# A change to a kernel

A Trainium2 kernel in raw Bass. Each change is traced through the code before it is run; then its result is given, and at the end why.

## The inputs

From the reference program:

~~~python
kernel_name = 'mk_metaformer_d2_conv_nchw128_67af74'
~~~

The reference program's inputs, by name, type and shape:

~~~text
x: float32 [4, 128, 128, 128]
L0_conv_w_off: float32 [18, 128, 3, 3]
L0_conv_w_conv: float32 [128, 128, 3, 3]
L0_ffn_router_w: float32 [128, 8]
L0_ffn_router_b: float32 [8]
L0_ffn_expert_w: float32 [8, 128, 128]
L0_ffn_expert_b: float32 [8, 128]
L1_conv_alphas: float32 [128, 128]
L1_conv_betas: float32 [128, 128]
L1_ffn_gate_w: float32 [64, 128]
L1_ffn_gate_b: float32 [64]
L1_ffn_weight1: float32 [64, 129, 512]
L1_ffn_weight2: float32 [64, 513, 128]
~~~

## The kernel

This version passes the check below. Parts that the changes do not touch are left out, as marked.

~~~python
from contextlib import ExitStack
import numpy as np
import concourse.bass as bass
from concourse import mybir
F32 = mybir.dt.float32
BF16 = mybir.dt.bfloat16
I32 = mybir.dt.int32
U32 = mybir.dt.uint32
ALU = mybir.AluOpType
ACT = mybir.ActivationFunctionType
AX = mybir.AxisListType
B, C, H, W = 4, 128, 128, 128
NG = B * H // 4
GI = H // 4
PR, PC = 134, 136
PIX = PR * PC
NPART = 120
E0, E1, HID = 8, 64, 512
class Once:
    def __init__(self, e):
        self.e, self.seen = e, {}
    def wait_ge(self, sem, value):
        if value > 0 and self.seen.get(sem.num, 0) < value:
            self.seen[sem.num] = value
            self.e.wait_ge(sem, value)
def retire(nc, sems):
    with nc.Block() as block:
        @block.gpsimd
# ... lines 29 to 45 stand in the diff
            e.wait_ge(centred, 1)
        @block.tensor
        def _(e):
            e.wait_ge(filled, 1)
            e.wait_ge(w_in, 16)
            e.matmul(T[:, :], k["ones"][:, :], k["wraw"][:, :], start=True, stop=True).then_inc(summed, 1)
        @block.sync
        def _(e):
            e.dma_start(k["wraw"][:, :], ins["wof"][:, :]).then_inc(w_in, 16)
            e.dma_start(k["ident"][:, :], ins["ident"][:, :]).then_inc(loaded, 16)
            e.dma_start(k["shift"][:, :, :], ins["shift"][:, :, :]).then_inc(loaded, 16)
# ... lines 57 to 75 stand in the diff
NI, NJ = 8, 8
NHALF = GI + 2
NU_, NWIN = 4, 9
NX, NTN, NYR, NOC = 10, 3, 12, 32
NST, NTP, NWH, NSR = 2, 3, 4, 12
# ... lines 81 to 114 left out
def order_a():
    at = {}
    def put(slot, *stage):
        at.setdefault(slot, []).append(stage)
    t0, samples, steps = 0, {}, {}
    for s in range(-4, NG + 3):
        cs = chunk(s) if 0 <= s < NG else range(0)
        steps[s] = t0
        for h in range(3 if len(cs) else 0):
            samples[t0 + 4 * h] = (quad_of(cs[0]), h)
            if len(cs) > 4:
                samples[t0 + 12 + 2 * h] = (quad_of(cs[4]), h)
        t0 += max(3 * len(cs), 12)
    end = t0
    for s in range(-4, NG + 3):
        t0 = steps[s]
        F, Z, N = s + 4, s + 2, s + 1
# ... lines 132 to 137 stand in the diff
            pairs = len(chunk(N)) // 2
            gap = 12 // pairs
            for i, p in enumerate(range(chunk(N)[0] // 2, chunk(N)[0] // 2 + pairs)):
                t = t0 + gap * i - 3
                put(t, "prod", 2 * p)
                put(t, "prod", 2 * p + 1)
                put(t + 1, "turn_s", 2 * p)
                put(t + gap // 2, "turn_s", 2 * p + 1)
        if 0 <= F < NG:
            put(t0 - 3, "turn", F)
            put(t0 - 1, "stats", F)
            put(t0 + 1, "scale", F)
            put(t0 + 4, "conv", F, 0)
            put(t0 + 8, "conv", F, 1)
            put(t0 + 4, "norm", F, 0)
            put(t0 + 5, "norm", F, 1)
            put(t0 + 6, "norm_out", F)
            put(t0 + 6, "y_out", F, 0)
            put(t0 + 10, "y_out", F, 1)
        if 0 <= Z < NG:
            put(t0 - 1, "zsum", Z)
            put(t0 + 1, "shift", Z)
            put(t0 + 2, "offs", Z)
            put(t0 + 3, "offs_out", Z)
            put(t0 + 4, "reach", Z)
            put(t0 + 3, "place", Z)
            put(t0 + 4, "hats", Z)
            put(t0 + 7, "bend", Z)
            put(t0 + 9, "clip", Z)
        if 0 <= s - 2 < NG:
            for t, slot in enumerate((1, 2, 3, 5, 6, 7, 9, 10, 11)):
                put(t0 + slot, "out", s - 2, t)
# ... lines 170 to 173 left out
    for slot in range(-12, end + 20):
        if slot in samples:
            Q, h = samples[slot]
            while h == 0 and windows < B * NHALF and (windows < NWH or last_quad(windows - NWH) < Q):
# ... lines 178 to 182 left out
def phase_a(nc, ctx, ins, k, xtp, offd, x1d):
    S = lambda name, shape, dt=F32: ctx.enter_context(nc.sbuf_tensor(name, shape, dt))
# ... lines 185 to 188 left out
    zz = S("a_zz", [128, 2, 4, 3, 18])
    on = S("a_on", [128, 2, 4, 18])
# ... lines 191 to 197 left out
    P = lambda name, shape: ctx.enter_context(nc.psum_tensor(name, shape, F32))
    TK = P("a_tk", [128, 4, 128])
    YO = P("a_yo", [128, 512])
    YB = [P("a_yb0", [128, 2, 162]), YO[:, 0:324].rearrange("p (r f) -> p r f", r=2)]
    OF = YO[:, 324:396].rearrange("p (r f) -> p r f", r=4)
    SB = P("a_sb", [128, 4, 512])
    OB = P("a_ob", [128, 512])
    sems = []
    def sem(name):
        sems.append(ctx.enter_context(nc.semaphore("a_" + name)))
# ... lines 208 to 222 stand in the diff
    for h in range(B * NHALF):
        total[h % NWH] += 16 * 4 * len(half_rows(h))
        win_count[h] = total[h % NWH]
    z_count, total = {}, 0
    for G in range(NG):
        total += 2 if G % GI < GI - 1 else 3
        z_count[G] = total
    def tensor(e):
        w = Once(e)
        for o in order:
            if o[0] == "turn":
                G = o[1]
                w.wait_ge(x_in[G % NX], 16 * (G // NX + 1))
                w.wait_ge(mv_ready, G)
                w.wait_ge(normed, 2 * G)
# ... lines 238 to 240 left out
            elif o[0] == "conv":
                _, G, h = o
                w.wait_ge(y_ready, 4 * (G - 1) + 2 * h + 2)
                if h:
                    w.wait_ge(on_ready, min(G - 2, NG - 1) + 1)
                for r in range(2):
                    t = e.matmul(YB[h][:, r, :], xin[:, G % NX, (2 * h + r) * 128:(2 * h + r + 1) * 128],
                                 k["wof"][:, :], start=True, stop=True)
                t.then_inc(convolved, 1)
            elif o[0] == "shift":
                G = o[1]
# ... lines 252 to 258 stand in the diff
            elif o[0] == "sample":
                _, Q, h = o
                m_ = quad(Q)[1]
                for j in range(2):
                    w.wait_ge(win_in[half_of(Q, j) % NWH], win_count[half_of(Q, j)])
                w.wait_ge(filled, 1)
                w.wait_ge(turned_s, quad(Q)[0] + m_)
                w.wait_ge(sr_ready, 3 * Q + h)
# ... lines 267 to 277 left out
            elif o[0] == "out":
                _, G, t_ = o
                w.wait_ge(x1_ready, G)
                w.wait_ge(sr_ready, 3 * quad_of(last_centre(G)) + 3)
                kr, kx = divmod(t_, 3)
# ... lines 283 to 285 left out
                for y, r, m in [(a, 0, m)] + ([(a + m - NSR, m, 4 - m)] if m < 4 else []):
                    rows = sr[:, y * 1152:(y + m) * 1152].rearrange("p (r t x) -> p r t x", r=m, t=9)
                    t = e.matmul(ob[:, r:r + m, :], k["wcv"][:, 3 * (2 - kr) + kx, :], rows[:, :, t_, :],
# ... lines 289 to 291 left out
    def scalar(e):
        w = Once(e)
        for o in order:
            if o[0] == "norm":
# ... lines 296 to 301 left out
                a.then_inc(normed, 1)
            elif o[0] == "norm_out":
                G = o[1]
                b, q = divmod(G, GI)
                dst = xtp[b * PIX + (4 * q + 3) * PC:b * PIX + (4 * q + 7) * PC, :].rearrange(
                    "(r w) c -> w r c", w=PC)[3:131]
                w.wait_ge(normed, 2 * G + 2)
                e.dma_start(dst, tn[:, G % NTN, :, :]).then_inc(tn_out[G % NTN], 16)
            elif o[0] == "offs_out":
                G = o[1]
                w.wait_ge(on_ready, G + 1)
                e.dma_start(offd[:, G * 72:G * 72 + 72],
                            on[:, G % 2, :, :].rearrange("p r f -> p (r f)")).then_inc(on_out[G % 2], 16)
            elif o[0] == "y_out":
                _, G, h = o
                b, q = divmod(G, GI)
                for r in (2 * h, 2 * h + 1):
# ... lines 319 to 323 left out
                    for first, slot, m in runs(b * H + y - 1 + k0, k1 - k0, NYR):
                        kr = first - (b * H + y - 1)
                        d = slot * 162 + kr * 54
                        a = e.activation(yr[:, d:d + 216 * m].rearrange("p (k f) -> p k f", f=216)[:, :, 0:54],
                                         YB[r // 2][:, r % 2, 54 * kr:54 * (kr + m)].rearrange(
# ... lines 329 to 341 stand in the diff
                w.wait_ge(hats_ready, G + 1)
                e.activation(v, v, ACT.Abs).then_inc(bent, 1)
            elif o[0] == "sample":
                _, Q, h = o
                n, m_ = quad(Q)
# ... lines 347 to 356 left out
                for kx in range(3):
                    x = max(0, 12 * h - kx)
                    m = min(31, 12 * h + 11 - kx) + 1 - x
                    for i, ni, kr, nk in parts:
                        d = sr[:, ((R - 2) % NSR + i + kr) * 1152 + kr * 384 + kx * 128 + x:][:, 0:1]
                        v = SB[:, 0, (9 * i + 3 * kr + kx) * 12 + x + kx - 12 * h:][:, 0:1]
                        a = e.copy(bass.AP(d.tensor, d.offset, [list(d.ap[0]), [1152, ni], [1536, nk], [32, 4], [1, m]]),
                                   bass.AP(v.tensor, v.offset, [list(v.ap[0]), [108, ni], [36, nk], [512, 4], [1, m]]))
                a.then_inc(sr_ready, 1)
    def vector(e):
# ... lines 367 to 369 left out
        e.memset(tt[:, :, 2304:2306], 0.0).then_inc(filled, 1)
        for o in order:
            if o[0] == "stats":
                G = o[1]
                w.wait_ge(turned, G + 1)
                w.wait_ge(rs_step, 4 * (G - 1))
                for i in range(4):
                    e.bn_stats(st[:, G % 2, i, :], TK[:, i, :]).then_inc(bn_done, 1)
                for i in range(4):
# ... lines 379 to 384 stand in the diff
                v = on[:, G % 2, :, :].rearrange("p r f -> p (r f)")
                e.tensor_reduce(k["fm"][:, G:G + 1], v, AX.X, ALU.max).then_inc(reached, 1)
                e.tensor_reduce(k["fm"][:, NG + G:NG + G + 1], v, AX.X, ALU.min).then_inc(reached, 1)
            elif o[0] == "clip":
                G = o[1]
                v = hh[:, G % 2, 0:len(chunk(G))].rearrange("p c t i -> p (c t i)")
                w.wait_ge(bent, G + 1)
                e.tensor_scalar(v, v, 1.0, 1.0, ALU.min, ALU.subtract).then_inc(clipped, 1)
            elif o[0] == "prod" and o[1] % 2 == 0:
# ... lines 394 to 397 left out
                w.wait_ge(clipped, G + 1)
                w.wait_ge(turned_s, n + 1 - NST)
                e.tensor_tensor(sx[:, n % NST, :, 0:NI * NJ].rearrange("p t (j i) -> p t j i", j=NJ),
                                hh[:, G % 2, i, :, None, 0:NI].to_broadcast([128, 9, NJ, NI]),
                                hh[:, G % 2, i, :, NI:NI + NJ, None].to_broadcast([128, 9, NJ, NI]),
                                ALU.mult).then_inc(weighed_dve, 1)
            elif o[0] == "turn_s":
                n = o[1]
                Q = quad_of(n)
                w.wait_ge(weighed_pool if n % 2 else weighed_dve, n // 2 + 1)
                w.wait_ge(sampled, 3 * (Q - NTP) + 3)
                e.transpose(tt[:, Q % NTP, 0:2304].rearrange("p (j a t x) -> p a t j x", j=2, a=4, t=9)[:, n - quad(Q)[0]],
                            sx[:, n % NST, :, :].rearrange("p t (j x) -> p t j x", j=2)).then_inc(turned_s, 1)
            elif o[0] == "residual":
# ... lines 412 to 414 left out
                e.tensor_tensor(xo[:, G % 2, :], OB[:, :], xin[:, G % NX, :], ALU.add).then_inc(x1_ready, 1)
    def gpsimd(e):
        w = Once(e)
        for o in order:
            if o[0] == "scale":
                G = o[1]
                i = G % 2
                w.wait_ge(mv_ready, G + 1)
                w.wait_ge(normed, 2 * G - 2)
                w.wait_ge(y_ready, 4 * (G - 1))
                e.tensor_scalar(rs[:, i, 0:4], mv[:, i, :, 1], 1e-6, None, ALU.add).then_inc(rs_step, 1)
# ... lines 426 to 430 left out
                e.tensor_scalar(rs[:, i, 0:4], rs[:, i, 0:4], -1.0, 0.0, ALU.mult, ALU.add).then_inc(rs_step, 1)
            elif o[0] == "prod" and o[1] % 2 == 1:
# ... lines 433 to 436 left out
                w.wait_ge(clipped, G + 1)
                w.wait_ge(turned_s, n + 1 - NST)
# ... lines 439 to 442 left out
            elif o[0] == "zsum":
                G = o[1]
                q = G % GI
                v = yr[:, 4 * G % NYR * 162:(4 * G % NYR + 4) * 162].rearrange("p (r k f) -> p r k f", r=4, k=3)
# ... lines 447 to 453 stand in the diff
                    e.tensor_tensor(z[:, 0:3], v[:, 0:3, 0, :], v[:, 0:3, 1, :], ALU.add).then_inc(z_step, 1)
                    e.tensor_copy(z[:, 3:4], v[:, 3:4, 1, :]).then_inc(z_step, 1)
                w.wait_ge(z_step, n - 1)
                r0 = 1 if q == 0 else 0
                e.tensor_tensor(z[:, r0:4], z[:, r0:4], v[:, r0:4, 2, :], ALU.add).then_inc(z_step, 1)
            elif o[0] == "hats":
                G = o[1]
                cs = chunk(G)
                w.wait_ge(filled, 1)
                w.wait_ge(oc_ready, G + 1)
                if G >= 2:
                    w.wait_ge(weighed_dve, products(chunk(G - 1)[0], 0))
                    w.wait_ge(weighed_pool, products(chunk(G - 1)[0], 1))
                for first, slot, m in runs(cs[0], len(cs), NOC):
                    i = first - cs[0]
                    v = oc[:, slot * 18:(slot + m) * 18].rearrange("p (c t d) -> p c t d", c=m, t=9)
                    e.tensor_tensor(hh[:, G % 2, i:i + m, :, 0:NI], v[:, :, :, 1:2].to_broadcast([128, m, 9, NI]),
                                    k["cx"][:, None, :, :].to_broadcast([128, m, 9, NI]), ALU.add)
                    y = (centre(first)[1] + 3) % 8
                    a = e.tensor_tensor(hh[:, G % 2, i:i + m, :, NI:NI + NJ], v[:, :, :, 0:1].to_broadcast([128, m, 9, NJ]),
                                        k["cy"][:, y:y + m, None, :].to_broadcast([128, m, 9, NJ]), ALU.add)
                a.then_inc(hats_ready, 1)
            elif o[0] == "place":
                G = o[1]
                b, q = divmod(G, GI)
                w.wait_ge(filled, 1)
                w.wait_ge(on_ready, G + 1)
                w.wait_ge(hats_ready, G - 3)
                n0 = b * NCB + 4 * q
                v = on[:, G % 2, :, :].rearrange("p r (k f) -> p r k f", k=3)
# ... lines 484 to 496 left out
                f.then_inc(oc_ready, 1)
    def sync(e):
        w = Once(e)
        for o in order:
            if o[0] == "load":
                G = o[1]
                b, q = divmod(G, GI)
                w.wait_ge(x1_ready, G + 1 - NX)
                e.dma_start(xin[:, G % NX, :],
                            ins["x"][b * 128:(b + 1) * 128, 4 * q * W:4 * q * W + 512]).then_inc(x_in[G % NX], 16)
# ... lines 507 to 512 stand in the diff
                    w.wait_ge(sampled, 3 * last_quad(h - NWH) + 3)
                for y in half_rows(h):
                    for q in range(4):
                        src = bass.AP(xtp.tensor, (b * PIX + (y + 3) * PC + 32 * q) * 128,
# ... lines 517 to 522 stand in the diff
                w.wait_ge(x1_ready, G + 1)
                e.dma_start(x1d[b * 128:(b + 1) * 128, 4 * q * W:4 * q * W + 512],
                            xo[:, G % 2, :]).then_inc(x1_out[G % 2], 16)
        for i in range(NTN):
            w.wait_ge(tn_out[i], 16 * ((NG - i + NTN - 1) // NTN))
        for i in range(2):
            w.wait_ge(on_out[i], 16 * ((NG - i + 1) // 2))
# ... lines 530 to 536 left out
    retire(nc, sems)
def far_flag(nc, ctx, k):
    S = lambda name, shape, dt=F32: ctx.enter_context(nc.sbuf_tensor(name, shape, dt))
    r = S("g_r", [128, 3])
    T = ctx.enter_context(nc.psum_tensor("g_t", [1, 512], F32))
    stepped, row, flagged = (ctx.enter_context(nc.semaphore("g_" + n)) for n in ("stepped", "row", "flagged"))
# ... lines 543 to 572 left out
def far_rows(nc, ins, k, xtp, offd, x1d):
    with ExitStack() as ctx:
        S = lambda name, shape, dt=F32: ctx.enter_context(nc.sbuf_tensor(name, shape, dt))
# ... lines 576 to 583 left out
        started = ctx.enter_context(nc.semaphore("f_started"))
# ... lines 585 to 604 left out
        sems = [ctx.enter_context(nc.semaphore("f_" + n)) for n in names]
        turned, stepped, indexed, summed, evicted, convolved, added, off_in, x_in, row_out = sems[:10]
        got = sems[10:]
        def row(b, y):
            with nc.Block() as block:
# ... lines 610 to 619 left out
                def _(e):
                    e.wait_ge(summed, 36)
# ... lines 622 to 637 left out
                def _(e):
# ... lines 639 to 652 left out
                    e.tensor_scalar(fr[:, 0], fr[:, 1], -1.0, 1.0, ALU.mult, ALU.add).then_inc(stepped, 1)
                    e.tensor_tensor(ps[:, :, :], fl[:, :, :], ct[:, :, :], ALU.add).then_inc(stepped, 1)
# ... lines 655 to 660 left out
                    e.scalar_tensor_tensor(out=xf[:, 0, :], in0=ps[:, :, 0], scalar=float(PC), in1=ps[:, :, 1],
                                           op0=ALU.mult, op1=ALU.add).then_inc(stepped, 1)
                    e.wait_ge(stepped, 11)
                    e.tensor_scalar(xf[:, 0, :], xf[:, 0, :], bb[:, 0:1], None, ALU.add).then_inc(stepped, 1)
                    e.wait_ge(stepped, 12)
                    for j, o in ((1, 1), (2, PC), (3, PC + 1)):
                        e.tensor_scalar(xf[:, j, :], xf[:, 0, :], float(o), None, ALU.add).then_inc(stepped, 1)
# ... lines 668 to 672 left out
                    e.tensor_scalar(ct[:, :, 0:1], ct[:, :, 0:1], 1.0, None, ALU.add).then_inc(stepped, 1)
# ... lines 674 to 676 left out
                    for t_ in range(9):
                        e.tensor_scalar(g[:, t_, 0, :], g[:, t_, 0, :], wt[:, 0, t_:t_ + 1], None,
                                        ALU.mult).then_inc(summed, 1)
                        for j in range(1, 4):
                            e.wait_ge(summed, 4 * t_ + j)
                            e.scalar_tensor_tensor(out=g[:, t_, 0, :], in0=g[:, t_, j, :],
                                                   scalar=wt[:, j, t_:t_ + 1], in1=g[:, t_, 0, :],
                                                   op0=ALU.mult, op1=ALU.add).then_inc(summed, 1)
                    e.wait_ge(convolved, 1)
                    e.wait_ge(x_in, 16)
                    e.tensor_tensor(xo[:, :], PO[:, 0:128], xr[:, :], ALU.add).then_inc(added, 1)
# ... lines 688 to 721 left out
NX1, NPB, NPT, NPC = 9, 3, 4, 2
# ... lines 723 to 728 left out
NCH, EC, NW, AHEAD = 8, 8, 8, 4
# ... lines 730 to 757 left out
    for G in range(NG):
# ... lines 759 to 775 left out
def phase_bc(nc, ctx, ins, k, x1d, x2d, x3d, pd):
    S = lambda name, shape, dt=F32: ctx.enter_context(nc.sbuf_tensor(name, shape, dt))
    ew = S("b_ew", [128, 8, 128]); iw = S("b_iw", [128, 136]); ebm = S("b_ebm", [128, 128])
    rb = S("b_rb", [128, 8]); al = S("b_al", [128, 128]); gw = S("b_gw", [128, 2, 128]); gb = S("b_gb", [128, 1])
    rev = S("b_rev", [128, 128])
    P = k["pw"][:, 0:NPB * 4096].rearrange("p (n r e x) -> p n r e x", n=NPB, r=4, e=8)
# ... lines 782 to 794 left out
    PS = lambda name, shape: ctx.enter_context(nc.psum_tensor(name, shape, F32))
    RD = PS("b_rd", [128, 2, 2, 256])
    ZE = [PS("b_z0", [128, 4, 128]), PS("b_z1", [128, 4, 128])]
    T2, T3, ZC, X = PS("b_t2", [128, 4, 128]), PS("b_t3", [128, 512]), PS("b_zc", [128, 4, 128]), PS("b_x", [128, 512])
    ident = k["ident"]
    sem = lambda n: ctx.enter_context(nc.semaphore("b_" + n))
    w_in, const_in, summed_w, centred, collected = (
        sem(n) for n in ("w_in", "const_in", "summed_w", "centred", "collected"))
    read, p_turned, mixed, turned2, scale_turned, filtered, turned3, gated = (
        sem(n) for n in ("read", "p_turned", "mixed", "turned2", "scale_turned", "filtered", "turned3", "gated"))
    lr_ready, nm_ready, exp_ready, x_free, xa_ready, placed, tn3_ready, tnT3_ready, summed = (
        sem(n) for n in ("lr_ready", "nm_ready", "exp_ready", "x_free", "xa_ready", "placed", "tn3_ready", "tnT3_ready", "summed"))
    cleared, stats1, stats2, stats3, r_step, lm_ready, w_step, p_ready, z_ready, x2_ready, x3_ready, \
        top_ready, best_ready = (sem(n) for n in (
            "cleared", "stats1", "stats2", "stats3", "r_step", "lm_ready", "w_step", "p_ready", "z_ready",
            "x2_ready", "x3_ready", "top_ready", "best_ready"))
    s_step, scaled = sem("s_step"), sem("scaled")
    x1_in = [sem(f"x1_in{i}") for i in range(NX1)]
    p_out = [sem(f"p_out{i}") for i in range(NPT)]
    P_in = [sem(f"P_in{i}") for i in range(NPB)]
    pb_in = [sem(f"pb_in{i}") for i in range(NPC)]
    x2_out = [sem(f"x2_out{i}") for i in range(3)]
    x2_in = [sem(f"x2_in{i}") for i in range(3)]
    x3_out = [sem(f"x3_out{i}") for i in range(3)]
    order = order_b()
# ... lines 820 to 829 left out
    def tensor(e):
        w = Once(e)
        w.wait_ge(w_in, 16 * 4)
        for j in range(2):
            e.matmul(ZE[j][:, :, :], k["ones"][:, :], ew[:, 4 * j:4 * j + 4, :], start=True, stop=True)
# ... lines 835 to 838 left out
        w.wait_ge(centred, 5)
        for o in order:
# ... lines 841 to 853 left out
                e.transpose(X[:, 0:128], pp[:, u, :], ident[:, :]).then_inc(p_turned, 1)
            elif stage == "turn_scale":
                w.wait_ge(scaled, G + 7)
                e.matmul(X[:, 0:4], rev[:, :], rs[:, u, 0:4], start=True, stop=True).then_inc(scale_turned, 1)
            elif stage == "experts":
# ... lines 859 to 872 stand in the diff
                for r in range(4):
                    t = e.transpose(T2[:, r, :], xn[:, u, r, :], ident[:, :])
                t.then_inc(turned2, 1)
            elif stage == "fourier":
                w.wait_ge(placed, G // GI * GI + GI)
# ... lines 878 to 892 left out
    def scalar(e):
        w = Once(e)
        w.wait_ge(const_in, 16 * 4)
        for o in order:
            stage, G = o
            u = G % 2
            if stage == "stats1":
                w.wait_ge(stats1, G + 1)
                w.wait_ge(r_step, R_STEPS * (G - 2) + 2)
                e.copy(lr[:, u].rearrange("p (a b) x -> p a b x", a=2), RD[:, :, :, 128:136]).then_inc(lr_ready, 1)
# ... lines 903 to 906 left out
            elif stage == "turn_p":
                w.wait_ge(p_turned, G + 1)
                w.wait_ge(mixed, G + 1 - NPT)
                w.wait_ge(p_out[G % NPT], 16 * (G // NPT))
                e.copy(pT[:, G % NPT, :], X[:, 0:128]).then_inc(x_free, 1)
            elif stage == "turn_scale":
                w.wait_ge(scale_turned, G + 1)
                e.copy(rsr[:, G, :], X[:, 0:4]).then_inc(x_free, 1)
            elif stage == "turn2":
# ... lines 916 to 918 left out
                e.copy(xa[:, G % 3], T2[:, :, :]).then_inc(xa_ready, 1)
            elif stage == "place":
# ... lines 921 to 923 left out
                e.copy(xf[:, unit[G], :, 127:0:-1], xn[:, u, :, 1:128]).then_inc(placed, 1)
# ... lines 925 to 932 left out
            elif stage == "turn3":
                w.wait_ge(turned3, G + 1)
                w.wait_ge(gated, G - 1)
                e.copy(tnT3[:, u, :], T3[:, :]).then_inc(tnT3_ready, 1)
            elif stage == "gate":
                w.wait_ge(gated, G + 1)
                w.wait_ge(summed, G - 2)
                e.activation(lo[:, G % 3, :], X[:, 0:256], ACT.Identity, bias=gb[:, 0:1]).then_inc(x_free, 1)
            elif stage == "sums":
# ... lines 942 to 946 left out
                e.activation(lo[:, G % 3, :], lo[:, G % 3, :], ACT.Exp, bias=nm[:, G % 3, :],
                             accum_out=cs[:, b, h:h + 1]).then_inc(summed, 1)
    def vector(e):
        w = Once(e)
        def products(G, r):
            w.wait_ge(P_in[G % NPB], 16 * (G // NPB + 1))
# ... lines 953 to 957 left out
        for t, v in ((ew[:, 0:4, :], ZE[0][:, :, :]), (ew[:, 4:8, :], ZE[1][:, :, :]), (iw[:, 128:136], X[:, 0:8]),
                     (al[:, :], X[:, 8:136])):
            e.scalar_tensor_tensor(out=t, in0=v, scalar=-1.0 / 128, in1=t, op0=ALU.mult, op1=ALU.add
                                   ).then_inc(centred, 1)
        e.scalar_tensor_tensor(out=gw[:, :, :], in0=X[:, 136:392].rearrange("p (a b) -> p a b", a=2),
                               scalar=-1.0 / 128, in1=gw[:, :, :], op0=ALU.mult, op1=ALU.add).then_inc(centred, 1)
        e.memset(m2[:, :, :, :], 3.0e38)
        e.memset(pp[:, :, :], 0.0)
        e.memset(pb[:, :, :], 0.0).then_inc(cleared, 1)
        e.memset(st[:, :, :, :], 1.0).then_inc(r_step, 1)
        w.wait_ge(const_in, 16 * 4)
        w.wait_ge(centred, 5)
        w.wait_ge(r_step, 1)
        for stage, G in order:
# ... lines 972 to 978 left out
            elif stage == "weights":
# ... lines 980 to 1013 left out
                if G < NG:
                    w.wait_ge(w_step, 4 * G + 1)
                    e.tensor_reduce(sm[:, u, :], pm[:, u], AX.X, ALU.add).then_inc(w_step, 1)
# ... lines 1017 to 1028 left out
            elif stage == "mixed":
                w.wait_ge(mixed, G + 1)
                w.wait_ge(turned2, G - 1)
                w.wait_ge(placed, G - 1)
                e.tensor_tensor(xn[:, u], ZE[u][:, :, :], x1[:, G % NX1], ALU.add).then_inc(x2_ready, 1)
# ... lines 1034 to 1062 left out
    def gpsimd(e):
        w = Once(e)
        for stage, G in order:
            u = G % 2
            if stage == "scales":
# ... lines 1068 to 1076 left out
                e.tensor_tensor(sv, st[:, u, c, 2], st[:, u, c, 5], ALU.add).then_inc(s_step, 1)
# ... lines 1078 to 1084 left out
                e.tensor_scalar(dd, dd, 0.5, 0.0, ALU.mult, ALU.add).then_inc(s_step, 1)
# ... lines 1086 to 1088 left out
                e.tensor_tensor(ss[:, u, 2, c], sv, dd, ALU.add).then_inc(s_step, 1)
# ... lines 1090 to 1093 left out
    def sync(e):
        w = Once(e)
        e.dma_start(ew[:, :, :], ins["ew"][:, :, :]).then_inc(w_in, 16)
        e.dma_start(iw[:, :], ins["iw"][:, :]).then_inc(w_in, 16)
        e.dma_start(al[:, :], ins["al"][:, :]).then_inc(w_in, 16)
        e.dma_start(gw[:, :, :], ins["gw"][:, :, :]).then_inc(w_in, 16)
        for t, n in ((rb, "rb"), (gb, "gb"), (rev, "rev")):
            e.dma_start(t[:, :], ins[n][:, :]).then_inc(const_in, 16)
        e.dma_start(ebm[:, :], ins["ebm"][:, :]).then_inc(const_in, 16)
        for stage, G in order:
# ... lines 1104 to 1108 left out
            elif stage == "p_out":
                w.wait_ge(x_free, users["turn_p", G] + 1)
                w.wait_ge(P_in[(G - NPT) % NPB], 16 * ((G - NPT) // NPB + 1))
                w.wait_ge(pb_in[(G - NPT) % NPC], 16 * ((G - NPT) // NPC + 1))
                e.dma_start(pd[G % NPT * 64:G % NPT * 64 + 64, :], pT[0:64, G % NPT, :]
                            ).then_inc(p_out[G % NPT], 16)
            elif stage == "spread":
                w.wait_ge(p_out[G % NPT], 16 * (G // NPT + 1))
                w.wait_ge(mixed, G + 1 - NPB)
# ... lines 1118 to 1166 left out
def phase_de(nc, ctx, ins, k, x3d, od, out):
    S = lambda name, shape, dt=F32: ctx.enter_context(nc.sbuf_tensor(name, shape, dt))
# ... lines 1169 to 1193 left out
    sem = lambda n: ctx.enter_context(nc.semaphore("d_" + n))
    b1_in, const_in, io_in = sem("b1_in"), sem("const_in"), sem("io_in")
    w_in = k["w_in"]
    got = [sem(f"got{i}") for i in range(8)]
    od_out, put = sem("od_out"), sem("put")
# ... lines 1199 to 1202 left out
        sem(n) for n in ("b1_turned", "pl_turned", "spread", "hidden", "turned_h", "project", "scattered", "turned"))
    b1_ready, exp_ready, plT_ready, ib_ready, hr_ready, gelu_ready, moved_act = (
        sem(n) for n in ("b1_ready", "exp_ready", "plT_ready", "ib_ready", "hr_ready", "gelu_ready", "moved_act"))
    cleared, top, index_ready, weight_ready, bn_done, mv_ready, pool_step, hb_ready, a_step, oo_ready, ov_ready, \
        xg_ready, moved_dve = (sem(n) for n in (
            "cleared", "top", "index_ready", "weight_ready", "bn_done", "mv_ready", "pool_step", "hb_ready",
            "a_step", "oo_ready", "ov_ready", "xg_ready", "moved_dve"))
    scale_step, bi_ready = sem("scale_step"), sem("bi_ready")
# ... lines 1211 to 1220 left out
    def w_ready(w, c):
        i = place[c]
        w.wait_ge(w_in[i % NW], 16 * (i // NW + 1) + (48 if i % NW < AHEAD else 0))
    def tensor(e):
# ... lines 1225 to 1273 left out
        for a in range(NP_):
            w.wait_ge(ov_ready, a + 1)
            w.wait_ge(xg_ready, a)
            for kk in range(8):
                D = IB[:, kk // 4, (kk % 4) * 128:(kk % 4 + 1) * 128]
# ... lines 1279 to 1281 left out
        for G in range(NG):
# ... lines 1283 to 1287 left out
    def scalar(e):
# ... lines 1289 to 1294 left out
        e.copy(b1t[:, :, :], P0[:, 0:256].rearrange("p (c e) -> p c e", c=4)).then_inc(b1_ready, 1)
# ... lines 1296 to 1299 left out
        for g in range(NGR + 1):
            if g < NGR:
                w.wait_ge(hidden, g + 1)
                w.wait_ge(turned_h, g - 1)
                e.copy(hr[:, g % 2, :], HB[g % 2][:, :]).then_inc(hr_ready, 1)
# ... lines 1305 to 1309 left out
            if g in (1, 9):
# ... lines 1311 to 1313 left out
                e.copy(ib[:, :, :].rearrange("p (a k) c -> p a (k c)", a=2), IB[:, :, :]).then_inc(ib_ready, 1)
        for G in range(NG):
# ... lines 1316 to 1326 left out
    def vector(e):
        w = Once(e)
        for a in range(NP_):
# ... lines 1330 to 1336 left out
            e.tensor_tensor(cf[:, a, :], cf[:, a, :], io[:, 1, :], ALU.add).then_inc(top, 1)
# ... lines 1338 to 1349 left out
            e.scalar_tensor_tensor(out=ixf[:, a, :], in0=ixf[:, a, :], scalar=base[:, a:a + 1], in1=wr[:, a, :],
                                   op0=ALU.add, op1=ALU.add).then_inc(top, 1)
# ... lines 1352 to 1356 left out
            e.tensor_reduce(sm[:, a, 0:1], gx[:, a, :], AX.X, ALU.add).then_inc(top, 1)
# ... lines 1358 to 1363 left out
        for a in range(NP_):
            for kk in range(8):
                w.wait_ge(got[kk], 16 * (a + 1))
                e.bn_stats(st[:, a, kk, :], xg[:, a, kk, :]).then_inc(bn_done, 1)
            for kk in range(8):
                w.wait_ge(bn_done, 8 * a + kk + 1)
                t = e.bn_aggr(mv[:, a, kk, :], st[:, a, kk, :])
            t.then_inc(mv_ready, 1)
            n = POOLS * a
            w.wait_ge(weight_ready, a + 1)
            w.wait_ge(mv_ready, a + 1)
# ... lines 1375 to 1379 left out
            e.tensor_reduce(cm[:, a, :], cw[:, a, 1, :], AX.X, ALU.add).then_inc(pool_step, 1)
# ... lines 1381 to 1383 left out
            for kk in range(1, 8):
                w.wait_ge(pool_step, n + 3 + kk)
                e.scalar_tensor_tensor(out=pl[:, a, :], in0=xg[:, a, kk, :], scalar=cw[:, a, 0, kk:kk + 1],
                                       in1=pl[:, a, :], op0=ALU.mult, op1=ALU.add).then_inc(pool_step, 1)
        w.wait_ge(b1_ready, 1)
        for g in range(NGR + 2):
# ... lines 1390 to 1397 left out
            if g >= 2:
# ... lines 1399 to 1405 left out
                if kk:
                    w.wait_ge(a_step, n + 1)
                    e.tensor_tensor(A[:, a], A[:, a], eq[:, :, :], ALU.add).then_inc(a_step, 1)
# ... lines 1409 to 1413 left out
        for a in range(NP_):
            w.wait_ge(ov_in[a], 16)
            e.tensor_tensor(ov[:, a, :], ov[:, a, :], b2r[:, :], ALU.add).then_inc(ov_ready, 1)
        for a in range(NP_):
            w.wait_ge(scattered, a + 1)
            xv = xg[:, a].rearrange("p (h k) c -> p h (k c)", h=2)
            e.tensor_tensor(xv, IB[:, :, :], xv, ALU.add).then_inc(xg_ready, 1)
        for G in range(0, NG, 2):
# ... lines 1422 to 1425 left out
    def gpsimd(e):
        w = Once(e)
        def scales(a):
            w.wait_ge(mv_ready, a + 1)
            e.tensor_scalar(rs[:, a, 0, :], mv[:, a, :, 1], 1e-5, None, ALU.add).then_inc(scale_step, 1)
# ... lines 1431 to 1444 left out
            for kk in range(8):
                e.tensor_scalar(bi[:, kk, :], k["ones"][:, :], ixf[:, a, kk:kk + 1], None,
                                ALU.mult).then_inc(bi_ready, 1)
        n = 0
# ... lines 1449 to 1455 stand in the diff
                n += 1
        w.wait_ge(put, 16 * n)
    def sync(e):
        w = Once(e)
# ... lines 1460 to 1464 left out
        for i in range(AHEAD, len(CHUNKS)):
# ... lines 1466 to 1469 left out
            if m == 1:
                e.dma_start(w1(c), chunk_source(ins, 1, c * EC, EC)).then_inc(w_in[i % NW], 16)
            else:
                e.dma_start(w2(c).rearrange("p e c o -> p e (c o)"), chunk_source(ins, 2, c * EC, EC)
                            ).then_inc(w_in[i % NW], 16)
        v = od[:, :].rearrange("(b g j) o -> j b g o", b=B, j=4)
        for q in range(2):
            w.wait_ge(oo_ready, 2 * q + 2)
            for j in range(4):
                e.dma_start(v[j, :, 8 * q:8 * q + 8, :], oo[32 * j:32 * j + B, 8 * q:8 * q + 8, :]).then_inc(od_out, 16)
# ... lines 1480 to 1482 left out
        for G in range(NG):
            w.wait_ge(put, 16 * 8 * (G // (2 * GI) + 1))
# ... lines 1485 to 1493 left out
def program(nc, ins, out, dbg):
    with ExitStack() as ctx:
        S = lambda name, shape, dt=F32: ctx.enter_context(nc.sbuf_tensor(name, shape, dt))
        D = lambda name, shape: dbg(name, shape)
# ... lines 1498 to 1502 left out
        xtp = D("xtp", [B * PIX, 128])
        offd = D("offd", [128, B * H * 18])
        x1d = D("x1d", [B * 128, H * W])
        x2d = D("x2d", [B * H * W, 128])
        x3d = D("x3d", [B * H * W, 128])
        pd = D("pd", [NPT * 64, 128])
        od = D("od", [B * E1, 128])
        with ExitStack() as ca:
            SA = lambda name, shape, dt=F32: ca.enter_context(nc.sbuf_tensor(name, shape, dt))
            k |= {"zero": SA("zero", [128, 640]), "wof": SA("wof", [128, 162]), "shift": SA("shift", [128, 3, 128]), "wcv": SA("wcv", [128, 9, 128]),
# ... lines 1513 to 1519 stand in the diff
                far_flag(nc, c1, k)
            far = nc.values_load(k["flag"][0:1, 0:1], min_val=0, max_val=1)
            with nc.If(far > 0):
                far_rows(nc, ins, k, xtp, offd, x1d)
        k |= {"cv": S("cv", [128, B // 2, 16 * GI]), "ci": S("ci", [128, B // 2, 16 * GI], U32),
              "cs": S("cs", [128, B // 2, 2 * GI]), "pw": S("pw", [128, AHEAD * 4096 + 512]),
              "w_in": [ctx.enter_context(nc.semaphore(f"d_w_in{i}")) for i in range(NW)]}
# ... lines 1527 to 1530 left out
def constants():
    ident = np.eye(128, dtype=np.float32)
    shift = np.zeros((128, 3, 128), np.float32)
    for kx in range(3):
        x = np.arange(max(0, 1 - kx), min(128, 129 - kx))
        shift[x + kx - 1, kx, x] = 1.0
# ... lines 1537 to 1576 left out
    ins, arrays = {}, {}
    for n, v in arr.items():
        arrays["in_" + n] = v
        ins[n] = nc.dram_tensor("in_" + n, v.shape, mybir.dt.from_np(v.dtype), kind="ExternalInput").ap()
# ... lines 1581 to 1586 left out
~~~

## The check

Each version is built for the chip and then run in the instruction-level simulator with its race detector on. The run must end, and the outputs must be finite and agree with the reference within bounds. A version can fail by a data race, a semaphore race, a deadlock, NaN or inf, wrong values, a read of memory that it has not written, or a refusal by the build. The simulator fills memory that was never written with NaN and refuses most reads of bytes that still belong to an earlier tile. The race detector takes semaphore waits and drains, with what follows from them, as order. Queue order serves between TensorE's matmuls and transposes, except in the row-tile case below; on another engine it does not order a compute instruction's write after an earlier compute instruction's read, whatever the distance. It also counts as data races, when nothing orders them, two engines on one PSUM bank and 32-partition quadrant, reads included; two matmuls from different row tiles of one tiling mode into one bank and quadrant; and two Pool instructions in which different Q7 cores both read or both write the same 16 partitions, the cores being counted from each operand's start partition. A wait on an engine's compute instruction covers its earlier compute instructions. Most reads of SBUF or PSUM bytes last written under another tensor's name are refused, padding included.

## Change 1, to the kernel above

~~~diff
--- before.py
+++ after.py
@@ -29,17 +29,17 @@
         def _(e):
             for s in sems:
                 e.sem_clear(s)
-def setup_phase(nc, ctx, ins, k, xtp):
+def setup_phase(nc, ctx, ins, k):
     sem = lambda n: ctx.enter_context(nc.semaphore("s_" + n))
-    zeroed, filled, loaded, w_in, border, summed, centred = (
-        sem(n) for n in ("zeroed", "filled", "loaded", "w_in", "border", "summed", "centred"))
+    filled, loaded, w_in, summed, centred = (
+        sem(n) for n in ("filled", "loaded", "w_in", "summed", "centred"))
     T = ctx.enter_context(nc.psum_tensor("s_t", [128, 162], F32))
     with nc.Block() as block:
         @block.vector
         def _(e):
-            e.memset(k["zero"][:, :], 0.0).then_inc(zeroed, 1)
             e.memset(k["mhalf"][:, :], -0.5)
             e.memset(k["ones"][:, :], 1.0).then_inc(filled, 1)
+            e.memset(k["zero"][:, :], 0.0)
             e.wait_ge(summed, 1)
             e.scalar_tensor_tensor(out=k["wof"][:, :], in0=T[:, :], scalar=-1.0 / 128, in1=k["wraw"][:, :],
                                    op0=ALU.mult, op1=ALU.add).then_inc(centred, 1)
@@ -57,19 +57,9 @@
             e.dma_start(k["wcv"][:, :, :], ins["wcv"][:, :, :]).then_inc(loaded, 16)
             e.dma_start(k["cx"][:, :, :], ins["cx"][:, :, :]).then_inc(loaded, 16)
             e.dma_start(k["cy"][:, :, :], ins["cy"][:, :, :]).then_inc(loaded, 16)
-            e.wait_ge(zeroed, 1)
-            for b in range(B):
-                v = xtp[b * PIX:(b + 1) * PIX, :]
-                for r0 in (0, 131):
-                    f = v[r0 * PC:(r0 + 3) * PC, :].rearrange("(p r) c -> p (r c)", p=102)
-                    e.dma_start(f, k["zero"][0:102, 0:512]).then_inc(border, 16)
-                g = v[3 * PC:131 * PC, :].rearrange("(r w) c -> r (w c)", w=PC)
-                e.dma_start(g[:, 0:384], k["zero"][:, 0:384]).then_inc(border, 16)
-                e.dma_start(g[:, 131 * 128:136 * 128], k["zero"][:, 0:640]).then_inc(border, 16)
             e.wait_ge(loaded, 80)
             e.wait_ge(w_in, 16)
-            e.wait_ge(border, 16 * 4 * B)
-    retire(nc, (zeroed, filled, loaded, w_in, border, summed, centred))
+    retire(nc, (filled, loaded, w_in, summed, centred))
 NCB = H + 2
 NCEN = B * NCB
 NQUAD = B * (GI + 1)
@@ -132,6 +122,9 @@
         if s == -4:
             for G in range(3):
                 put(t0, "load", G)
+            put(t0, "border", 0)
+        if s % GI == GI // 2 and s // GI + 1 < B:
+            put(t0 + 6, "border", s // GI + 1)
         if 3 <= s + 7 < NG:
             put(t0 + 6, "load", s + 7)
         if 0 <= N < NG:
@@ -208,15 +201,16 @@
         return sems[-1]
     turned, convolved, shifted, sampled, conv_out = (
         sem(n) for n in ("turned", "convolved", "shifted", "sampled", "conv_out"))
-    normed, y_ready, on_ready, bent, sr_ready = (sem(n) for n in ("normed", "y_ready", "on_ready", "bent", "sr_ready"))
-    filled, bn_done, mv_ready, reached, clipped, weighed_dve, turned_s, x1_ready = (
-        sem(n) for n in ("filled", "bn_done", "mv_ready", "reached", "clipped", "weighed_dve", "turned_s", "x1_ready"))
+    normed, y_ready, bent, sr_ready = (sem(n) for n in ("normed", "y_ready", "bent", "sr_ready"))
+    filled, bn_done, mv_ready, on_ready, reached, clipped, weighed_dve, turned_s, x1_ready = (
+        sem(n) for n in ("filled", "bn_done", "mv_ready", "on_ready", "reached", "clipped", "weighed_dve", "turned_s", "x1_ready"))
     rs_step, z_step, oc_ready, hats_ready, weighed_pool = (
         sem(n) for n in ("rs_step", "z_step", "oc_ready", "hats_ready", "weighed_pool"))
     x_in = [sem(f"x_in{i}") for i in range(NX)]
     tn_out = [sem(f"tn_out{i}") for i in range(NTN)]
     on_out = [sem(f"on_out{i}") for i in range(2)]
     x1_out = [sem(f"x1_out{i}") for i in range(2)]
+    border_out = sem("border_out")
     win_in = [sem(f"win_in{i}") for i in range(NWH)]
     order = order_a()
     win_count, total = {}, [0] * NWH
@@ -252,7 +246,7 @@
                 w.wait_ge(z_step, z_count[G])
                 w.wait_ge(on_ready, G)
                 w.wait_ge(y_ready, 4 * min(G + 2, NG))
-                for kx in range(3):
+                for kx in (0, 2):
                     t = e.matmul(OF[:, :, :], k["shift"][:, kx, :], zz[:, G % 2, :, kx, :], start=(kx == 0),
                                  stop=(kx == 2))
                 t.then_inc(shifted, 1)
@@ -329,13 +323,6 @@
                                              "p (k f) -> p k f", f=54),
                                          ACT.Identity, bias=k["zero"][:, 0:1], scale=rs[:, G % 2, 4 + r:5 + r])
                     a.then_inc(y_ready, 1)
-            elif o[0] == "offs":
-                G = o[1]
-                w.wait_ge(shifted, G + 1)
-                w.wait_ge(on_out[G % 2], 16 * (G // 2))
-                w.wait_ge(oc_ready, G - 1)
-                w.wait_ge(reached, 2 * (G - 1))
-                e.copy(on[:, G % 2, :, :], OF[:, :, :]).then_inc(on_ready, 1)
             elif o[0] == "bend":
                 G = o[1]
                 v = hh[:, G % 2, 0:len(chunk(G))].rearrange("p c t i -> p (c t i)")
@@ -379,6 +366,13 @@
                     w.wait_ge(bn_done, 4 * G + i + 1)
                     a = e.bn_aggr(mv[:, G % 2, i, :], st[:, G % 2, i, :])
                 a.then_inc(mv_ready, 1)
+            elif o[0] == "offs":
+                G = o[1]
+                w.wait_ge(shifted, G + 1)
+                w.wait_ge(on_out[G % 2], 16 * (G // 2))
+                w.wait_ge(oc_ready, G - 1)
+                w.wait_ge(reached, 2 * (G - 1))
+                e.tensor_tensor(on[:, G % 2, :, :], OF[:, :, :], zz[:, G % 2, :, 1, :], ALU.add).then_inc(on_ready, 1)
             elif o[0] == "reach":
                 G = o[1]
                 w.wait_ge(on_ready, G + 1)
@@ -447,7 +441,7 @@
                 z = zz[:, G % 2, :, :, :].rearrange("p r k f -> p r (k f)")
                 n = z_count[G]
                 w.wait_ge(y_ready, 4 * G + (5 if q < GI - 1 else 4))
-                w.wait_ge(shifted, G - 1)
+                w.wait_ge(on_ready, G - 1)
                 if q < GI - 1:
                     e.tensor_tensor(z, v[:, :, 0, :], v[:, :, 1, :], ALU.add).then_inc(z_step, 1)
                 else:
@@ -507,6 +501,7 @@
             elif o[0] == "window":
                 h = o[1]
                 b, i = divmod(h, NHALF)
+                w.wait_ge(border_out, 16 * 4 * (b + 1))
                 for g in range(max(0, i - 1), min(i, GI - 1) + 1):
                     w.wait_ge(tn_out[(b * GI + g) % NTN], 16 * ((b * GI + g) // NTN + 1))
                 if h >= NWH:
@@ -517,6 +512,14 @@
                                       [[128, NI], [NU_ * 128, NWIN], [1, 128]])
                         d = 32 * q + NI * ((y + 3) % 4)
                         e.dma_start(win[d:d + NI, h % NWH, :, :], src).then_inc(win_in[h % NWH], 16)
+            elif o[0] == "border":
+                v = xtp[o[1] * PIX:(o[1] + 1) * PIX, :]
+                for r0 in (0, 131):
+                    f = v[r0 * PC:(r0 + 3) * PC, :].rearrange("(p r) c -> p (r c)", p=102)
+                    e.dma_start(f, k["zero"][0:102, 0:512]).then_inc(border_out, 16)
+                g = v[3 * PC:131 * PC, :].rearrange("(r w) c -> r (w c)", w=PC)
+                e.dma_start(g[:, 0:384], k["zero"][:, 0:384]).then_inc(border_out, 16)
+                e.dma_start(g[:, 131 * 128:136 * 128], k["zero"][:, 0:640]).then_inc(border_out, 16)
             elif o[0] == "x1_out":
                 G = o[1]
                 b, q = divmod(G, GI)
@@ -859,14 +862,13 @@
                 w.wait_ge(x2_ready, G - 1)
                 w.wait_ge(x_free, users["turn_p", G] + 1)
                 w.wait_ge(z_ready, G + 1)
-                w.wait_ge(pb_in[G % NPC], 16 * (G // NPC + 1))
-                e.matmul(ZE[u][:, :, :], ebm[:, :], pb[:, G % NPC, :], start=True, stop=False)
                 for x in range(4):
-                    e.matmul(ZE[u][:, :, :], ew[:, x, :], P[:, G % NPB, :, x, :], start=False, stop=False)
+                    e.matmul(ZE[u][:, :, :], ew[:, x, :], P[:, G % NPB, :, x, :], start=(x == 0), stop=False)
             elif stage == "experts2":
                 for x in range(4, 8):
-                    t = e.matmul(ZE[u][:, :, :], ew[:, x, :], P[:, G % NPB, :, x, :], start=False, stop=(x == 7))
-                t.then_inc(mixed, 1)
+                    e.matmul(ZE[u][:, :, :], ew[:, x, :], P[:, G % NPB, :, x, :], start=False, stop=False)
+                w.wait_ge(pb_in[G % NPC], 16 * (G // NPC + 1))
+                e.matmul(ZE[u][:, :, :], ebm[:, :], pb[:, G % NPC, :], start=False, stop=True).then_inc(mixed, 1)
             elif stage == "turn2":
                 w.wait_ge(x2_ready, G + 1)
                 w.wait_ge(xa_ready, G)
@@ -1449,7 +1451,6 @@
         for a in range(NP_):
             w.wait_ge(xg_ready, a + 1)
             for kk in range(8):
-                w.wait_ge(put, 16 * n)
                 e.indirect_dma_start(
                     out=x3d[:, :], out_offset=bass.IndirectOffsetOnAxis(ap=gi[:, a, kk:kk + 1], axis=0),
                     in_=xg[:, a, kk, :], in_offset=None).then_inc(put, 16)
@@ -1513,7 +1514,7 @@
                   "cx": SA("cx", [128, 9, NI]), "cy": SA("cy", [128, 14, NJ])}
             with ExitStack() as c0:
                 k["wraw"] = c0.enter_context(nc.sbuf_tensor("wraw", [128, 162], F32))
-                setup_phase(nc, c0, ins, k, xtp)
+                setup_phase(nc, c0, ins, k)
             with ExitStack() as c1:
                 phase_a(nc, c1, ins, k, xtp, offd, x1d)
             with ExitStack() as c1:
~~~

### Trace

**Step 1, the hunks in order.**
- `setup_phase`: loses `xtp`, `zeroed`, `border` and the border DMAs. The memset of `k["zero"]` moves after `filled`.
- `order_a`: stage `border` 0 at s = -4, and 1 to 3 at s = 16, 48, 80.
- Phase A semaphores: `on_ready` moves to the vector list, and `border_out` is new.
- Tensor `shift`: kx runs over (0, 2) into `OF`, in bank `a_yo`.
- Scalar loses `offs`. Vector gains it as a `tensor_tensor` of `OF` and `zz[..., 1, :]`.
- Pool `zsum` waits `on_ready` G-1 instead of `shifted` G-1.
- Sync: `window` waits `border_out`, and `border` issues four DMAs.
- Phase BC: the `ebm`/`pb` matmul goes last in the `ZE[u]` group, with its `pb_in` wait.
- Phase DE: the wait on `put` before each indirect scatter is gone.
- `program`: the call signature changes.

**Step 2, `zero`.** Does anything read it before it is written? Its memset precedes the vector's `centred` increment, and Pool has `e.wait_ge(centred, 1)`. A wait on that instruction covers the earlier memset. Its printed readers, the activation bias and the border DMAs, are in phase A, after that block and `retire`. The write is therefore ahead of them.

**Step 3, border shapes and counts.** Three rows are 3·136 = 408 pixels, and 408/102 = 4 pixels = 512 floats, matching `zero[0:102, 0:512]`. Columns 0 to 2 are 384 floats and columns 131 to 135 are 640. `norm_out` writes columns 3 to 130 of rows 3 to 130, so no byte is shared. Each stage has four DMAs, 64 increments. Sync issues border 0 at slot 0, before the windows, which belong with samples starting at about slot 48. The first window of b = 1 waits 128, comes near s = 31, and border 2 is issued at s = 48. Border 3 comes at s = 80, ahead of b = 3 near s = 96. No later border DMA is in flight at the first wait of each b, and `Once` drops the repeats. The lines that place windows exactly are left out.

**Step 4, `shift` without kx = 1.** For kx = 1, `x = np.arange(0, 128)` and `shift[x, 1, x] = 1.0`, an identity. Adding `zz[:, G % 2, :, 1, :]`, shape [128, 4, 18], gives the same sum. The group still starts at kx = 0 and stops at kx = 2. The operands are one PSUM input, one SBUF input and an SBUF output, which is legal on VectorE.

**Step 5, does the vector's read of `OF` collide with scalar's read of `YB[1]` in `a_yo`?** Shift G waits `y_ready` 4·(G+2), so scalar has finished group G+1. The next `YB[1]` matmul is conv (G+2, 1), which waits `on_ready` `min(G, NG-1)+1` = G+1, the vector's increment for `offs` G. Scalar can use that result only after the conv. With G = 0: shift waits 8, and conv (2, 1) waits `on_ready` 1. At G = 127, shift waits 512, when all `y_out` are done. The bank is handed over in both directions.

**Step 6, `zz` and `on`.** `offs` G waits `shifted` G+1, and tensor waited for `z_count[G]` before it, so `zz` is complete. `zsum` G overwrites the slot of G-2 after `on_ready` G-1, which is exactly `offs` G-2. `on` is reused after `on_out`, `oc_ready` and `reached`, all of which moved with the block. Scalar's lost `shifted` wait could have protected `yr`. `convolved` for conv G follows tensor's shift G-2, which waited for that `z_step`, so the order survives through tensor. `offs` at t0+2 depends on t0+1, and its users stand at t0+3 or later, so no cycle appears.

**Step 7, experts.** `ZE[u]` now starts at x = 0, which clears its bank's bits; x = 1 to 7 and `ebm` add. `mixed` is incremented by the last matmul, so the reads of `P` and `pb` are both behind it. `pb_in` is waited for before the read. The release wait for `pb` is in left-out lines. The sum differs only in rounding.

**Step 8, the scatter.** There are now eight DMAs per `a` with only `w.wait_ge(xg_ready, a + 1)` between groups. In the earlier version scatter n waited `put` 16·n, so scatters were serial. Can two name one row of `x3d`? `gi[:, a, kk]` holds the kk-th pick of 128 (sample, expert) rows. The code builds `bi` from `ixf`, forms `eq`, adds it into `A`, and uses matmuls into `IB` to add into `xg`. That machinery appears to sum contributions for a pixel picked by several experts, so repeated pixels are expected. Sixty-four experts with eight picks give 512 picks among 16384 pixels per sample; even uniform picks give about eight repeats. Most fall in different kk. Scatters 0 and 1, and so on, can then write the same 128-float row with nothing ordering them. The Trainium skill's "DMA: Bandwidth & Descriptors" states that DMAs on one engine or queue are not ordered and that only the completion semaphore orders them. The bytes may be equal, but an unordered write pair is still a race.

**Step 9, the count of `put`.** Sync waits `16 * 8 * (G // (2 * GI) + 1)`, so 128 for G < 64. Scatters 8 to 15 may start once `xg_ready` is 2, with no wait for 128. A completion part of scatter 8 can fill the count while scatter 7 is unfinished. The same page warns of exactly this for a semaphore shared by DMAs in flight. This is a semaphore race as well, met at the end of the first eight scatters. Only the final 256 is unambiguous. Source `xg` is not rewritten after `xg_ready` in the printed lines.

**Step 10, weighing.** The setup, border, offset and expert changes close. The removed `put` wait leaves two faults. Overlapping scatter writes can meet from the second scatter on, before the 128 count matters, so a data race is the first forecast. It rests on repeated picks in the data and on the detector following indirect rows. If it does not follow them, the 128 wait makes a semaphore race the likely report.

Verdict before the run: it fails with a data race (chance of passing: 23 in 100).

### Result

The version failed with a data race.

~~~text
RaceCondition: Single-core race (core 0)
WRITE(x3d) without proper synchronization with prior op WRITE(x3d) that updates d_put to 16, but this WRITE only waited on d_put >= 0. Both are SDMA packets (numbered per (queue, engine) ring, over the whole run, in the order their producers registered them): prior is packet #16 on SWDGE queue 0 (qPoolDynamic) engine 6; current is packet #17 on SWDGE queue 0 (qPoolDynamic) engine 0: different SDMA engines of one queue, and nothing but a waited semaphore orders packets across engines. Remedy: wait the earlier DMA's semaphore before issuing the later one, or keep every packet of one destination  [cut]
Prior Instruction I-56473 :  PL DMACopy out=[dt.float32@x3d_set:[[128, 65536], [1, 128]]] in=[dt.float32@d_xg_set:[[2048, 128], [1, 128]], dt.int32@d_gi_set:[[16, 128], [1, 1]], R[Pool_last_index_56471]] queue=qPoolDynamic mode=Copy oob_is_err=True cce_op=AluOpType.bypass single_packet=False ant_dge_precooked=False  update:S[d_put]+=16
Current Instruction I-56476 :  PL DMACopy out=[dt.float32@x3d_set:[[128, 65536], [1, 128]]] in=[dt.float32@d_xg_set+128:[[2048, 128], [1, 128]], dt.int32@d_gi_set+1:[[16, 128], [1, 1]], R[Pool_last_index_56474]] queue=qPoolDynamic mode=Copy oob_is_err=True cce_op=AluOpType.bypass single_packet=False ant_dge_precooked=False  update:S[d_put]+=16
~~~

## Trying a fix

Step 8 found this fault: I-56473 and I-56476 are the scatters for kk = 0 and kk = 1, both writing `x3d`, and the second only waited on `d_put` >= 0 because the change dropped `w.wait_ge(put, 16 * n)`. Restoring that line orders every pair and also settles the count of step 9.

~~~diff
--- before.py
+++ after.py
@@ -1452,4 +1452,5 @@
             w.wait_ge(xg_ready, a + 1)
             for kk in range(8):
+                w.wait_ge(put, 16 * n)
                 e.indirect_dma_start(
                     out=x3d[:, :], out_offset=bass.IndirectOffsetOnAxis(ap=gi[:, a, kk:kk + 1], axis=0),
~~~

With the wait back, scatter n starts only after all n earlier ones have landed, as in the passing kernel, so neither the row overlap nor the shared count of `put` remains. The run had already reached the last phase, so the border, offset and expert changes went through the detector before it. What is left is the comparison of values: the expert sum and the offset sum round differently, and the picks could in principle shift. Chance of passing: 90 in 100.

The patched version passed the check.

The patched version passed, which confirms the missing wait on `put` as the fault; it was not run on a chip. The patch cures it and gives up the scatter part of the change: the scatters no longer overlap. Two equal rows inside one scatter would still lie beyond any wait; whether picks repeat there rests on left-out lines. The pass came with the border, offset and expert edits in place.

## Why change 1 failed

The rule is in the Trainium skill's "DMA: Bandwidth & Descriptors": sharing a queue does not order the writes of two DMAs, and a waited completion semaphore does. Before the change each scatter waited for all earlier ones through `put`, which kept both the writes and the 128 count safe.

On a chip the write order is equally free. Whether that order would change stored data depends on repeated rows holding unequal bytes, and the lines that would settle this are partly left out.

The trace in hindsight. The forecast was right, and step 8 decided it. Step 2 is false in a detail: it gives `e.wait_ge(centred, 1)` to Pool, but line 46 directly follows the vector's `.then_inc(centred, 1)` on line 45, so it is the vector's own wait. It still stands behind the memset of `k["zero"]`, so the step's conclusion holds.

Recounted: 64·8 = 512 picks, 512·511/2/16384 is about 8 repeats, and 16·8 = 128 and 16·16 = 256 for `put`.

Step 8's repeated pixels rest on left-out top-k and `eq` lines, and the message does not print the rows. Step 3's window slots and step 7's `pb` release also rest on left-out lines.

Step 9's second fault was not reported by the failing run. It is absent from the patched version: scatter 8 there waits for `put` 128, so no later increment can fill that count.

To carry over. When a wait between indirect DMA writes to one tensor is removed, check whether two of them can name the same row, and whether any engine waits for an intermediate value of their shared semaphore; the queue orders neither the writes nor the completions.
